# A change to a kernel

A Trainium2 kernel in raw Bass. Each change is traced through the code before it is run; then its result is given, and at the end why.

## The inputs

From the reference program:

~~~python
kernel_name = 'mk_decoder_preln_d2_seqx_r8_8f3ab1'
~~~

The reference program's inputs, by name, type and shape:

~~~text
x: float32 [32, 128, 128]
ctx_1024: float32 [32, 77, 128]
L0_attn_W_attn: float32 [128, 384]
L0_attn_b_attn: float32 [384]
L0_attn_W_proj: float32 [128, 128]
L0_attn_b_proj: float32 [128]
L0_xattn_ln1_w: float32 [128]
L0_xattn_ln1_b: float32 [128]
L0_xattn_ln2_w: float32 [128]
L0_xattn_ln2_b: float32 [128]
L0_xattn_Wq: float32 [128, 1024]
L0_xattn_Wkv: float32 [128, 2048]
L0_xattn_Wo: float32 [1024, 128]
L0_ffn_w_gate: float32 [384, 128]
L0_ffn_w_up: float32 [384, 128]
L0_ffn_w_down: float32 [128, 384]
L1_attn_w_qkv: float32 [384, 128]
L1_attn_w_out: float32 [128, 128]
L1_attn_b_out: float32 [128]
L1_xattn_Wq: float32 [128, 128]
L1_xattn_bq: float32 [128]
L1_xattn_Wkv: float32 [128, 256]
L1_xattn_bkv: float32 [256]
L1_xattn_Wproj: float32 [128, 128]
L1_xattn_bproj: float32 [128]
L1_ffn_gate_w: float32 [64, 128]
L1_ffn_gate_bias: float32 [64]
L1_ffn_eg_w: float32 [64, 64, 128]
L1_ffn_eu_w: float32 [64, 64, 128]
L1_ffn_ed_w: float32 [64, 128, 64]
L1_ffn_sg_w: float32 [128, 128]
L1_ffn_su_w: float32 [128, 128]
L1_ffn_sd_w: float32 [128, 128]
~~~

## The kernel

This version passes the check below. Parts that the changes do not touch are left out, as marked.

~~~python
from contextlib import ExitStack
import concourse.bass as bass
import numpy as np
from concourse import mybir
F32 = mybir.dt.float32
BF16 = mybir.dt.bfloat16
F32R = mybir.dt.float32r
I16 = mybir.dt.int16
U16 = mybir.dt.uint16
ALU = mybir.AluOpType
ACT = mybir.ActivationFunctionType
AX = mybir.AxisListType
B, T, C, L = 32, 128, 128, 77
H, D = 16, 8
HC, NC = 4, 4
# ... lines 16 to 21 left out
def wait(engine, semaphore, value):
    if isinstance(semaphore, Count):
        semaphore, value = semaphore.semaphore, value + semaphore.before
    if not isinstance(value, int) or value > 0:
        engine.wait_ge(semaphore, value)
# ... lines 27 to 36 left out
class Attention:
    def __init__(self, keys, cross, paired, first_value, split_weights, measures_context, causal, mask, wq, wk, wv, wo, bq, bk, bv, base):
        self.keys, self.cross, self.first_value, self.split_weights = keys, cross, first_value, split_weights
        self.paired, self.ahead = paired, 8 if paired else 6
# ... lines 41 to 45 left out
        self.q_rows = self.k_rows = self.ones = None
        self.s = self.earlier = self.later = None
    def queries(self, b, c):
# ... lines 49 to 57 left out
    def maxima(self, b):
        if self.paired:
            return self.q_pack[DATA:128, b // 2 % RING, :, b % 2, :]
        return self.q_pack[DATA:128, b % SLOTS, :, :]
    def wait_loaded(self, engine, b):
        if self.paired:
            wait(engine, self.s.loaded[b // 2 % SLOTS], 80 * (b // 2 // SLOTS) + 80)
        else:
            wait(engine, self.s.loaded[b % SLOTS], 80 * (b // SLOTS) + 80)
class Count:
    def __init__(self, semaphore, before):
        self.semaphore, self.before = semaphore, before
class AttentionSemaphores:
# ... lines 71 to 74 left out
    def __init__(self, sem, stage):
# ... lines 76 to 82 left out
        self.queries = count("queries", B)
        self.keys = count("keys", B)
        self.query_lows = count("query_lows", B)
        self.key_lows = count("key_lows", B)
        self.packed = count("packed", 48 * B)
        self.loaded = [Count(sem[f"loaded{k}"], (0, 20 * B, 30 * B)[stage]) for k in range(SLOTS)]
        self.valued = count("valued", B)
        self.values = count("values", B)
        self.widened = count("widened", B)
        self.scores = count("scores", NC * B)
        self.maxed = count("maxed", NC * B)
        self.max_t = count("max_t", B)
        self.max_s = count("max_s", B)
        self.scores_t = count("scores_t", NC * B)
# ... lines 97 to 106 left out
        self.updated = count("updated", B)
        self.measured = count("measured", B)
# ... lines 109 to 114 stand in the diff
DATA = HC * FED
SUM = D
def place(a, b):
    if not isinstance(b, int) or 0 <= b < B:
        return a, b
    if b >= B and a.later is not None:
# ... lines 121 to 124 left out
def over_sequences(body):
    for b in range(B):
        body(b, b % SLOTS)
# ... lines 128 to 131 left out
def attention_tensor(pe, nc, m, a, tail=None, in_gap=None):
    def transpose_inputs(a, q, v, maxima_before):
        s = a.s
        wait(pe, s.normed, q + 2)
        wait(pe, s.values, q)
        wait(pe, s.max_s, maxima_before)
        for k in range(2):
            last = nc.tensor.transpose(m.front[:, 128 * k:128 * k + 128], m.xn[:, k, :], m.ident[:])
        if a.cross:
            wait(pe, s.keys, q)
# ... lines 142 to 145 left out
    def ask(a, q):
        wait(pe, a.s.inputs_t, q + 2)
        wait(pe, a.s.keys, q)
        nc.tensor.matmul(m.asked[:, 0:256], a.wq, m.xt[:], start=True, stop=True)
    def key(a, q):
        n = 2 * a.columns
        nc.tensor.matmul(m.asked[:, 256:256 + n], a.wk, m.ct[:, 0:n] if a.cross else m.xt[:], start=True, stop=True)\
            .then_inc(a.s.keyed.semaphore, 2)
    def value(a, q, maxima_before):
        wait(pe, a.s.values, q)
        wait(pe, a.s.max_s, maxima_before)
# ... lines 157 to 165 left out
    def scores(a, b, u, c):
# ... lines 167 to 173 left out
        nc.tensor.matmul(bank.rearrange("p (h k) -> p h k", h=HC), a.queries(b, c)[0:DATA], a.keys_of_heads(b, c)[0:DATA],
                         start=a.mask is None, stop=True)\
            .then_inc(s.scores.semaphore, 1)
    def transpose_maxima(a, b, values_before):
        wait(pe, a.s.maxed, NC * b + NC)
        wait(pe, a.s.values, values_before)
        nc.tensor.matmul(m.front[DATA:128, 0:128], m.nmx[:, b % 2].rearrange("p h k c -> p (h k c)").bitcast(F32), m.ident[:],
                         start=True, stop=True)\
            .then_inc(a.s.max_t.semaphore, 1)
    def scores_t(a, b, u, c):
        s, j = a.s, NC * b + c
        if c == 0:
            wait(pe, s.max_s, b + 1)
        wait(pe, s.exped, j - 1)
        bank = m.flip[c % 2]
        for h in range(HC):
            last = nc.tensor.matmul(bank[0:a.keys, 128 * h:128 * h + 128], a.keys_of_head(b, c, h),
                                    a.queries(b, c), start=True, stop=True)
        last.then_inc(s.scores_t.semaphore, 1)
# ... lines 193 to 203 left out
    def transpose_sums(a, b):
        wait(pe, a.s.sums_s, b + 1)
        wait(pe, a.s.updated, b)
# ... lines 207 to 215 left out
    def body(b, u):
        before, front = place(a, b - 1), place(a, b - u % 2 + a.ahead)
        maxima_before = b + 2 - (B if front and front[0] is not a else 0)
        for c in range(NC):
# ... lines 220 to 247 left out
            if c == 3 and place(a, b + 2):
                owner, n = place(a, b + 2)
                done = b - u % 2 + a.ahead + 2 * (u % 2)
                transpose_maxima(owner, n, min(done, B) if isinstance(b, int) and a.later is None else done if owner is a else done - B)
            if tail is not None and isinstance(b, int):
                tail(b, c)
    def front(q, v, maxima_before):
        transpose_inputs(a, q, v, maxima_before)
# ... lines 256 to 261 stand in the diff
        front(2, 1, 0)
        pe.wait_ge(m.s.masks, m.masks_in)
        for c in range(NC):
            scores(a, 0, 0, c)
        transpose_maxima(a, 0, 4)
        front(4, 0, 1)
# ... lines 268 to 273 left out
        pe.wait_ge(m.s.sloped, 16 * SLOTS + 16)
# ... lines 275 to 284 left out
def attention_scalar(act, nc, m, a, rest_roots=None, tail=None, in_gap=None):
    def copy_inputs(a, q):
        wait(act, a.s.transposed, q + 2)
        wait(act, a.s.valued, q)
        if a.cross:
            nc.scalar.copy(m.ct[:, 0:2 * a.columns].rearrange("p (k t) -> p k t", k=2),
                           m.asked[:, 0:256].rearrange("p (k t) -> p k t", k=2)[:, :, 0:a.columns])
        nc.scalar.copy(m.xt[:], m.front[:, 0:256]).then_inc(a.s.inputs_t.semaphore, 2)
    def query(a, q, high):
        if high:
            nc.scalar.activation(m.q_hi[:], m.asked[:, 0:256], ACT.Identity, bias=a.bq, scale=float(D) ** -0.5)\
                .then_inc(a.s.queries.semaphore, 2)
        else:
            wait(act, a.s.keyed, q + 2)
            wait(act, a.s.packed, 48 * q)
            nc.scalar.activation(m.q_lo[:], m.asked[:, 0:256], ACT.Identity, bias=a.bq, scale=float(D) ** -0.5)
    def key(a, q, high):
        n = 2 * a.columns
        if high:
            nc.scalar.activation(m.k_hi[:, 0:n], m.asked[:, 256:256 + n], ACT.Identity, bias=a.bk, scale=1.0)\
                .then_inc(a.s.keys.semaphore, 2)
        else:
            nc.scalar.activation(m.k_lo[:, 0:n], m.asked[:, 256:256 + n], ACT.Identity, bias=a.bk, scale=1.0)
    def copy_maxima(a, b):
        wait(act, a.s.max_t, b + 1)
        nc.scalar.copy(a.maxima(b), m.front[DATA:128, 0:128].unsqueeze(1).broadcast_to([128 - DATA, NC, T]))\
            .then_inc(a.s.max_s.semaphore, 1)
    def exponentials(a, b, c):
        s, j = a.s, NC * b + c
        wait(act, s.scores_t, j + 1)
        wait(act, s.weighted, j - NC + 1)
        nc.scalar.activation(m.pt[0:a.keys, c, :, :].rearrange("p h t -> p (h t)"), m.flip[c % 2][0:a.keys, :],
                             ACT.Exp).then_inc(s.exped.semaphore, 1)
# ... lines 318 to 326 left out
    def body(b, u):
        before, front = place(a, b - 1), place(a, b - u % 2 + a.ahead)
        for c in range(NC):
            exponentials(a, b, c)
# ... lines 331 to 339 stand in the diff
                copy_inputs(*front)
            if c == 0 and u % 2 == 1 and front:
                query(*front, high=False)
            if c == 1 and u % 2 == 1 and front:
                query(*front, high=True)
                key(*front, high=False)
            if c == 2 and u % 2 == 1 and front:
                key(*front, high=True)
            if c == 3 and before:
# ... lines 349 to 361 stand in the diff
                copy_maxima(a, q // 2 - 1)
    over_sequences(body)
    if a.later is None:
        copy_sums(a, B - 1)
        if in_gap is not None:
# ... lines 367 to 370 left out
def attention_vector(dve, nc, m, a, link, rest_statistics=None, rest_norms=None, tail=None, in_gap=None):
    def normalise(a, q):
        wait(dve, a.s.transposed, q)
        for k in range(2):
            last = nc.vector.tensor_scalar(m.xn[:, k, :], tok(m.x, q + k), one(m.rstd, q + k), one(m.shift, q + k),
                                           ALU.mult, ALU.add)
        last.then_inc(a.s.normed.semaphore, 2)
    def values(a, q):
        wait(dve, a.s.valued, q + 2)
        if a.first_value:
            dst = m.v0[:, q:q + 2] if isinstance(q, int) else m.v0[:, bass.ds(q, 2)]
            nc.vector.tensor_copy(dst, m.front[:, 128:130])
        nc.vector.tensor_copy(two(a.v_store, q)[0:a.keys], m.front[0:a.keys, 256:512]).then_inc(a.s.values.semaphore, 2)
    def maxima(a, b, c):
        s, j = a.s, NC * b + c
        wait(dve, s.scores, j + 1)
        if c == 0:
            wait(dve, s.max_t, b - 1)
        nc.vector.tensor_reduce(m.nmx[:, b % 2, :, 0, c],
                                m.score[c % 2][:, 0:HC * a.columns].rearrange("p (h k) -> p h k", h=HC)[:, :, 0:a.keys],
                                AX.X, ALU.max, negate=True).then_inc(s.maxed.semaphore, 1)
    def heads_out(a, b):
# ... lines 393 to 398 left out
        nc.vector.tensor_tensor(m.o[:].rearrange("p (h d) -> p h d", d=D), sums[:, :, 0:D],
                                m.rs[:].unsqueeze(2).broadcast_to([128, H, D]), ALU.mult).then_inc(s.heads_out.semaphore, 1)
    def update(a, b):
        wait(dve, a.s.projected_out, b + 1)
        wait(dve, a.s.based, b + 1)
        nc.vector.tensor_tensor(tok(m.x, b), m.back[:, 128:256], tok(m.x, b), ALU.add)\
            .then_inc(a.s.updated.semaphore, 1)
    def statistics(a, b):
        wait(dve, a.s.updated, b + 1)
        nc.vector.bn_stats(m.stats[:, b, :] if isinstance(b, int) else
                           m.stats[:, bass.ds(b, 1), :].rearrange("p a k -> p (a k)"), tok(m.x, b))\
            .then_inc(a.s.measured.semaphore, 1)
    def context_statistics(b):
        dve.wait_ge(m.s.ctx_in, 16 * SLOTS)
        nc.vector.bn_stats(m.cstats[0:L, b, :] if isinstance(b, int) else
                           m.cstats[0:L, bass.ds(b, 1), :].rearrange("p a k -> p (a k)"),
                           tok(m.ctx, b)[0:L]).then_inc(m.s.stats, 1)
    def body(b, u):
        for c in range(NC):
# ... lines 418 to 420 left out
            if c == 1 and a.measures_context and exists(b - SLOTS):
                context_statistics(b - SLOTS)
            if c == 3 and a.measures_context and isinstance(b, int) and b >= B - SLOTS:
                context_statistics(b)
            if c == 1 and a.later is not None and isinstance(b, int) and b == B - a.ahead - 4:
# ... lines 426 to 437 stand in the diff
                normalise(*place(a, b + a.ahead + 2))
            if c == 1 and u % 2 == 1 and place(a, b - 1 + a.ahead):
                values(*place(a, b - 1 + a.ahead))
            if c < NC - 1 and place(a, b + 2):
                maxima(*place(a, b + 2), c + 1)
            elif c == NC - 1 and place(a, b + 3):
# ... lines 444 to 449 stand in the diff
        normalise(a, 2)
        if rest_statistics is not None:
            rest_statistics()
        values(a, 0)
        normalise(a, 4)
        if rest_norms is not None:
# ... lines 456 to 468 left out
    if a.later is None:
# ... lines 470 to 476 left out
        wait(dve, a.s.measured, B)
def attention_pool(pool, nc, m, a, fill_later=None, tail=None):
# ... lines 479 to 483 left out
    def query_lows(a, q):
        wait(pool, a.s.queries, q + 2)
        nc.gpsimd.tensor_tensor(m.q_lo[:], m.q_lo[:], m.q_hi[:].bitcast(F32), ALU.subtract)\
            .then_inc(a.s.query_lows.semaphore, 2)
    def key_lows(a, q):
        wait(pool, a.s.keys, q + 2)
        n = 2 * a.columns
        nc.gpsimd.tensor_tensor(m.k_lo[:, 0:n], m.k_lo[:, 0:n], m.k_hi[:, 0:n].bitcast(F32), ALU.subtract)\
            .then_inc(a.s.key_lows.semaphore, 2)
    def widen_values(a, b, u):
        wait(pool, a.s.values, b + 1)
        wait(pool, a.s.weighted, NC * (b - 1))
        nc.gpsimd.tensor_copy(m.vx[0:a.keys, u % 2, :, 0:D],
                              tok(a.v_store, b)[0:a.keys].rearrange("p (h d) -> p h d", d=D)).then_inc(a.s.widened.semaphore, 1)
# ... lines 498 to 502 left out
    def body(b, u):
# ... lines 504 to 533 left out
def attention_sync(sp, m, a, load_context=None, load_experts=None, load_more=None):
    def save(a, places, v):
        for src, rows, part in places:
            view = src[:] if src in (m.q_lo, m.k_lo) else src[:].bitcast(F32)
            sp.dma_start(rows[v, :, PART * part:PART * part + PART].rearrange("j r c t -> (r c) j t"),
                         view[:, 0:rows.shape[-1]]).then_inc(a.s.packed.semaphore, 16)
    def save_queries(a, q):
        v = q // 2 % 2
        wait(sp, a.s.query_lows, q + 2)
        if a.paired and q >= SLOTS:
            a.wait_loaded(sp, q - SLOTS)
        elif q == SLOTS:
            a.wait_loaded(sp, 0)
            a.wait_loaded(sp, 1)
        save(a, ((m.q_hi, a.q_rows, 0), (m.q_lo, a.q_rows, 1), (m.q_hi, a.q_rows, 2)), v)
    def save_keys(a, q):
        wait(sp, a.s.key_lows, q + 2)
        save(a, ((m.k_hi, a.k_rows, 0), (m.k_hi, a.k_rows, 1), (m.k_lo, a.k_rows, 2)), q // 2 % 2)
    def load_rows(a, b):
        s, u, v = a.s, b % SLOTS, b // 2 % 2
        wait(sp, s.packed, 96 * (b // 2) + 96)
        wait(sp, s.scores_t, NC * (b - SLOTS) + NC)
        at = 128 * (b % 2)
        sp.dma_start(a.q_pack[0:DATA, u, :, :].bitcast(F32),
                     a.q_rows[v].rearrange("j r c t -> (j r) c t")[:, :, at:at + 128]).then_inc(s.loaded[u].semaphore, 16)
        for j in range(HC):
            sp.dma_start(a.k_diag[FED * j:FED * j + FED, u, j, :, :].bitcast(F32),
                         a.k_rows[v, j, :, :, at:at + a.columns]).then_inc(s.loaded[u].semaphore, 16)
    def load_pair(a, p):
        s = a.s
        wait(sp, s.packed, 96 * p + 96)
        wait(sp, s.scores_t, NC * 2 * (p - RING + 1))
        sp.dma_start(a.q_pack[0:DATA, p % RING, :, :, :].rearrange("r c k t -> r (c k t)").bitcast(F32),
                     a.q_rows[p % 2].rearrange("j r c t -> (j r) (c t)")).then_inc(s.loaded[p % SLOTS].semaphore, 16)
        for j in range(HC):
            sp.dma_start(a.k_diag[FED * j:FED * j + FED, p % RING, j, :, :].bitcast(F32), a.k_rows[p % 2, j])\
                .then_inc(s.loaded[p % SLOTS].semaphore, 16)
    def body(b, u):
# ... lines 572 to 581 left out
    def by_sequences(b):
        if place(a, b + SLOTS):
            load_rows(*place(a, b + SLOTS))
        if b % 2 == 1 and place(a, b - 1 + a.ahead):
            save_queries(*place(a, b - 1 + a.ahead))
            save_keys(*place(a, b - 1 + a.ahead))
    def by_pairs(b):
        if b % 2 == 1 and place(a, b + a.ahead + 1) and place(a, b + a.ahead + 1)[0].cross:
            load_context(place(a, b + a.ahead + 1)[1])
        if b % 2 == 0 and place(a, b - 2 + a.ahead):
            save_queries(*place(a, b - 2 + a.ahead))
            save_keys(*place(a, b - 2 + a.ahead))
# ... lines 594 to 612 stand in the diff
    pool.wait_ge(s.raw[u], 16 + 8 * (k - u))
    nc.gpsimd.tensor_copy(m.w_hi[:, :, at], m.raw[:, u, :, :]).then_inc(s.split_hi, 1)
    pool.wait_ge(s.split_hi, k + 1)
    nc.gpsimd.tensor_tensor(m.w_lo[:, :, at], m.raw[:, u, :, :], m.w_hi[:, :, at].bitcast(F32),
                            ALU.subtract).then_inc(s.split, 1)
class WideSemaphores:
    def __init__(self, sem, stage):
# ... lines 620 to 628 left out
        self.queries = sem(f"{stage}_queries")
        self.scores = sem(f"{stage}_scores")
# ... lines 631 to 641 left out
        self.updated = sem(f"{stage}_updated")
        self.scaled = sem(f"{stage}_scaled")
        self.summed = sem(f"{stage}_summed")
        self.measured = sem(f"{stage}_measured")
# ... lines 646 to 658 left out
def wide_tensor(pe, nc, m, s, first):
# ... lines 660 to 671 left out
    def transpose_inputs(p, v, k, asked):
        pe.wait_ge(s.latents, 2 * p + 1)
        pe.wait_ge(s.contexts, 2 * p + 1)
        wait(pe, s.queries, asked)
        for part in range(2):
            last = nc.tensor.transpose(m.ask[:, 128 * part:128 * part + 128], m.kv[:, v, k, part, :], m.ident[:])
        last.then_inc(s.transposed, 1)
    def ask(p, v, c):
        wait(pe, s.queries, XC * p + c)
        if c == 0:
            pe.wait_ge(s.inputs_lo, p + 1)
        for h in range(2):
            last = in_parts(m.ask[:, 256 * h:256 * h + 256].rearrange("p (k t) -> p k t", k=2),
                            m.score_hi[:, 2 * c + h, :], m.score_lo[:, 2 * c + h, :],
                            m.kvt_hi[:, v, :, :], m.kvt_lo[:, v, :, :])
        last.then_inc(s.asked, 1)
    def scores(p, v, n):
        j, c, k = STEPS * p + n, n // 2, n % 2
        pe.wait_ge(s.queries, XC * p + c + 1)
        wait(pe, s.exped, j - 1)
        for h in range(2):
            last = nc.tensor.matmul(m.score[k][:, KP * h:KP * h + KW], m.qs[:, c % 2, h, k, :],
                                    m.kvt[:, v, k, 0:KW], start=True, stop=True)
        last.then_inc(s.scores, 1)
# ... lines 696 to 705 left out
    def weigh(p, v, n):
# ... lines 707 to 712 left out
        for part in range(2):
            keys = slice(256 * part, 256 * part + 256)
# ... lines 715 to 733 left out
    def body(p, v):
# ... lines 735 to 780 left out
    def run():
        pe.wait_ge(s.weight_lows, 8)
        pe.wait_ge(m.s.zeros, 6)
        over_pairs(body)
        weigh(PAIRS - 1, 1, STEPS - 1)
        project_out(PAIRS - 1, 1, XC - 1)
        transpose_output(PAIRS - 1, 0)
    return tail, second_scores, run
def wide_scalar(act, nc, m, s):
    def copy_inputs(p, v, k):
        act.wait_ge(s.transposed, 2 * p + k + 1)
        wait(act, s.scores, STEPS * (p - 1))
        nc.scalar.copy(m.kvt_hi[:, v, k, :], m.ask[:, 0:128])
        nc.scalar.copy(m.kvt[:, v, k, :], m.ask[:, 0:256]).then_inc(s.inputs_t, 1)
# ... lines 795 to 816 left out
    def body(p, v):
# ... lines 818 to 855 left out
    def run():
        over_pairs(body)
        copy_heads(PAIRS - 1, 1, XC - 1)
        copy_output(PAIRS - 1)
    return tail, first_exponentials, run
def wide_vector(dve, nc, m, s, first, link):
# ... lines 862 to 867 left out
    def normalise(p, i):
# ... lines 869 to 878 left out
    def maxima(p, v, n):
        j, k = STEPS * p + n, n % 2
        dve.wait_ge(s.scores, j + 1)
        nc.vector.tensor_reduce(m.nmax[:, k, 0:2],
                                m.score[k][:, 0:2 * KP].rearrange("p (h k) -> p h k", h=2)[:, :, 0:KW],
                                AX.X, ALU.max, negate=True).then_inc(s.maxed, 1)
# ... lines 885 to 935 left out
    def body(p, v):
# ... lines 937 to 992 left out
    def run():
# ... lines 994 to 1007 left out
def wide_pool(pool, nc, m, s, first):
# ... lines 1009 to 1041 left out
    def body(p, v):
# ... lines 1043 to 1059 left out
    def run():
        wait(pool, first.scores_t, NC * B)
        inputs(0, 0, 2)
        inputs(0, 0, 3)
        wait(pool, first.weighted, NC * B)
        nc.gpsimd.memset(m.pw[:, :, :, KW:256], 0.0).then_inc(m.s.zeros, 1)
        probabilities(0, 0, 0)
        probabilities(0, 0, 1)
        over_pairs(body)
    return tail, run
FI, FT = 384, 3
GB = 4
G = B // GB
QW, QN = GB * T, G
QMAX, WQMAX, QBLOCK = 32767.0, 7.0, 32
MAGIC = 1.5 * 2.0 ** 23
class FeedForwardSemaphores:
    def __init__(self, sem, stage):
        self.local_max = sem(f"{stage}_local_max")
        self.all_max = sem(f"{stage}_all_max")
        self.scaled = sem(f"{stage}_scaled")
# ... lines 1081 to 1097 left out
        self.updated = sem(f"{stage}_updated")
        self.measured = sem(f"{stage}_measured")
(SX, IX, SU, FU, SG, FG, S2, F2, SO, FO) = range(10)
QUANTISE_STEPS = 16
def quantise_weights(dve, nc, m, n):
    w, at, count = (m.wug, 0, 2 * FT * C // QBLOCK) if n < 8 else (m.wdn, 24, FI // QBLOCK)
    flat, blocks = w[:], w[:].rearrange("p (n k) -> p n k", k=QBLOCK)
# ... lines 1105 to 1123 left out
    else:
        last = nc.vector.tensor_tensor(blocks, blocks, s.unsqueeze(2).broadcast_to(wide), ALU.mult)
    last.then_inc(m.s.quantised, 1)
# ... lines 1127 to 1133 stand in the diff
            .then_inc(s.local_max, 1)
        dve.wait_ge(s.all_max, n + 1)
# ... lines 1136 to 1154 left out
    def group_max(g, t):
        dve.wait_ge(s.copied, 2 * FT * g + FT * (t + 1))
# ... lines 1157 to 1167 left out
    nc.vector.memset(m.tmp[:, 7:8], 0.0).then_inc(s.scaled, 1)
    scale_of(global_max(m.amax[:, 0:G], 2), col(SX), SU)
    nc.vector.tensor_scalar(m.tmp[:, 5:6], col(SG), 1.0 / 65536.0, None, ALU.mult).then_inc(s.scaled, 1)
# ... lines 1171 to 1189 left out
    nc.vector.tensor_scalar(m.tmp[:, 4:5], col(S2), col(SU), None, ALU.mult).then_inc(s.scaled, 1)
# ... lines 1191 to 1201 left out
    dve.wait_ge(s.scaled, 3)
    scale_of(global_max(m.amax[:, 3 * G:4 * G], 4), m.tmp[:, 4:5], SO)
    nc.vector.memset(m.tmp[:, 7:8], 0.0).then_inc(s.scaled, 1)
    def round_hidden(n):
        dve.wait_ge(s.sums, G + n + 1)
        wait(dve, s.hidden_out, n - 1)
        nc.vector.tensor_scalar(m.sig[:, n % 2, :], block(m.gate, n), MAGIC, None, ALU.subtract).then_inc(s.hidden, 1)
    def update(n):
        dve.wait_ge(s.hidden_out, n + 1)
        x = block_x(m, n)
        nc.vector.scalar_tensor_tensor(x, m.bank[n % 4][:], col(SO), x, ALU.mult, ALU.add).then_inc(s.updated, 1)
    def statistics(n):
        dve.wait_ge(s.updated, n + 1)
        for b in range(GB * n, GB * n + GB):
            nc.vector.bn_stats(m.stats[:, b, :], tok(m.x, b)).then_inc(s.measured, 1)
    round_hidden(0)
    for n in range(G):
        if n + 1 < G:
# ... lines 1220 to 1228 stand in the diff
    col = lambda k: m.scal[:, k:k + 1]
    def copy_inputs(g):
        act.wait_ge(s.transposed, g + 1)
        wait(act, s.projected, 2 * FT * (g - 1))
        nc.scalar.activation(m.rqt[:, g % 2, :], m.bank[6][:], ACT.Identity, bias=m.magic[:, 1:2]).then_inc(s.rounded_t, 1)
    def copies(g):
        for t in range(2 * FT):
            act.wait_ge(s.projected, 2 * FT * g + t + 1)
            at = g * BW + t % FT * QW
            nc.scalar.copy((m.up if t < FT else m.gate)[:, at:at + QW], m.bank[t][:]).then_inc(s.copied, 1)
# ... lines 1239 to 1243 left out
    def sigmoid(n):
        act.wait_ge(s.gates, n + 1)
        wait(act, s.rounded_sigmoids, n - 1)
        nc.scalar.activation(m.sig[:, n % 2, :], m.g16[:, n % 3, :], ACT.Sigmoid, scale=col(SG)).then_inc(s.sigmoids, 1)
    def round_up(n):
        nc.scalar.activation(block(m.up16, n), block(m.up, n), ACT.Identity, scale=col(FU)).then_inc(s.ups, 1)
    def rounding_sum(n, k):
        nc.scalar.activation(block(m.gate, n), block(m.gate, n), ACT.Identity, bias=m.magic[:, 0:1], scale=col(k))\
            .then_inc(s.sums, 1)
# ... lines 1253 to 1259 left out
    act.wait_ge(s.scaled, 1)
    round_gate(0)
    for n in range(G):
# ... lines 1263 to 1265 left out
        if n == 1:
            act.wait_ge(s.scaled, 2)
        if n % 2 == 1:
            round_up(n // 2)
    act.wait_ge(s.scaled, 3)
    diagonals = m.k_diag1[:].rearrange("p u h c t -> p (u h c) t")
    def fill(n):
        return nc.scalar.copy(diagonals[:, RING * n:RING * n + RING, :],
                              m.blocks[:, RING * n:RING * n + RING].unsqueeze(2).broadcast_to([128, RING, 2 * T]))
    act.wait_ge(s.ups, G // 2)
    for n in range(G):
        rounding_sum(n, F2)
# ... lines 1278 to 1290 stand in the diff
                            m.wug[:, t * 128:t * 128 + 128], m.ident[:])
    for t in range(FT):
# ... lines 1293 to 1295 left out
    def transpose_inputs(g):
        pe.wait_ge(s.input_sums, g + 1)
        wait(pe, s.rounded_t, g)
        for q in range(GB):
            last = nc.tensor.transpose(m.bank[6][:, q * 128:q * 128 + 128], m.rq[:, g % 2, q * 128:q * 128 + 128],
                                       m.ident[:])
        last.then_inc(s.transposed, 1)
    def group(g):
        pe.wait_ge(s.rounded_t, g + 1)
        for t in range(2 * FT):
            wait(pe, s.copied, 2 * FT * (g - 1) + t + 1)
# ... lines 1307 to 1314 left out
    pe.wait_ge(s.copied, 2 * FT * G)
    def down(n):
        pe.wait_ge(s.hidden, n + 1)
        wait(pe, s.updated, n - 3)
        for q in range(GB):
            for t in range(FT):
                last = nc.tensor.matmul(m.bank[n % 4][:, q * 128:q * 128 + 128],
                                        m.sig[:, n % 2, t * QW + q * 128:t * QW + q * 128 + 128],
                                        m.wdn_t[:, t * 128:t * 128 + 128], start=t == 0, stop=t == FT - 1)
# ... lines 1324 to 1329 stand in the diff
        nc.gpsimd.partition_all_reduce(m.gmax[:, n:n + 1], m.lmax[:, n:n + 1], 128,
                                       bass.bass_isa.ReduceOp.max).then_inc(s.all_max, 1)
# ... lines 1332 to 1335 left out
class ExpertSemaphores:
    def __init__(self, sem, stage):
# ... lines 1338 to 1343 left out
        self.scores = sem(f"{stage}_scores")
# ... lines 1345 to 1358 left out
        self.updated = sem(f"{stage}_updated")
def moe_tensor(pe, nc, m, s):
    def transpose_inputs(g):
        pe.wait_ge(s.normed, g + 1)
        for q in range(GB):
            last = nc.tensor.transpose(m.misc[:, q * 128:q * 128 + 128], m.xg[:, q, :], m.ident[:])
        last.then_inc(s.x_t, 1)
# ... lines 1366 to 1405 left out
    def body(g, u):
        before, after = group_exists(g - 1), group_exists(g + 1)
# ... lines 1408 to 1439 left out
def moe_scalar(act, nc, m, s):
    def copy_inputs(g):
        act.wait_ge(s.x_t, g + 1)
        wait(act, s.x_lo, g)
        nc.scalar.copy(m.xf[:], m.misc[:]).then_inc(s.x_f, 1)
# ... lines 1445 to 1465 left out
    def body(g, u):
        before, after = group_exists(g - 1), group_exists(g + 1)
# ... lines 1468 to 1489 left out
def moe_vector(dve, nc, m, s):
    def normalise(g):
        wait(dve, s.x_t, g)
        for q in range(GB):
            b = GB * g + q
            last = nc.vector.tensor_scalar(m.xg[:, q, :], tok(m.x, b), one(m.rstd, b), one(m.shift, b),
                                           ALU.mult, ALU.add)
        last.then_inc(s.normed, 1)
# ... lines 1498 to 1504 left out
        at = ROUTE_STEPS * g + n
# ... lines 1506 to 1585 left out
    def body(g, u):
        before, after = group_exists(g - 1), group_exists(g + 1)
# ... lines 1588 to 1608 left out
def moe_pool(pool, nc, m, s):
# ... lines 1610 to 1619 left out
    def body(g, u):
# ... lines 1621 to 1630 left out
def moe_sync(sp, m, s, out, x_view):
# ... lines 1632 to 1648 left out
    def body(g, u):
# ... lines 1650 to 1663 left out
def inverse_root(nc, m, s, link, n, value, out, p, at=slice(0, B)):
# ... lines 1665 to 1672 left out
def variances(nc, m, s, link, stats, p=128, at=slice(0, B)):
    st, t0, t1, var = stats[0:p, at], m.t0[0:p, at], m.t1[0:p, at], m.var[0:p, at]
    link(nc.vector.tensor_tensor(t0, st[:, :, 1], st[:, :, 4], ALU.subtract))
    link(nc.vector.tensor_tensor(t0, t0, t0, ALU.mult))
    link(nc.vector.tensor_tensor(t1, st[:, :, 2], st[:, :, 5], ALU.add))
    link(nc.vector.tensor_scalar(t1, t1, 1.0 / C, None, ALU.mult))
    link(nc.vector.scalar_tensor_tensor(var, t0, 0.25, t1, ALU.mult, ALU.add))
    nc.vector.tensor_scalar(m.vare[0:p, at], var, EPS, None, ALU.add).then_inc(s.to_root, 1)
def norms(nc, m, s, link, n, stats, rstd, shift, p=128, at=slice(0, B)):
    st, t0 = stats[0:p, at], m.t0[0:p, at]
    inverse_root(nc, m, s, link, n, m.vare[0:p, at], rstd[0:p, at], p, at)
    link(nc.vector.tensor_tensor(t0, st[:, :, 1], st[:, :, 4], ALU.add))
    link(nc.vector.scalar_tensor_tensor(shift[0:p, at], t0, -0.5, rstd[0:p, at], ALU.mult, ALU.mult))
def norm_vector(nc, m, s, link, n, stats, rstd, shift, p=128):
    variances(nc, m, s, link, stats, p)
    norms(nc, m, s, link, n, stats, rstd, shift, p)
def renorm_begin(nc, m, s, link, at):
    t0, rstd = m.t0[:, at], m.rstd[:, at]
# ... lines 1691 to 1735 left out
def root_scalar(act, nc, m, s, n, p=128, at=slice(0, B)):
    act.wait_ge(s.to_root, n)
    nc.scalar.activation(m.root[0:p, at], m.vare[0:p, at], ACT.Sqrt).then_inc(s.rooted, 1)
def program(nc, io, out):
    arena = ExitStack()
    with arena:
# ... lines 1742 to 1752 left out
        m.stats = sb("stats", [128, B, 6])
        m.cstats = sb("cstats", [128, B, 6])
        m.rstd = sb("rstd", [128, B])
        m.shift = sb("shift", [128, B])
# ... lines 1757 to 1760 left out
        m.root = sb("root", [128, B])
# ... lines 1762 to 1769 left out
        m.c.root = sb("c_root", [128, B])
# ... lines 1771 to 1793 left out
        m.blocks = sb("blocks", [128, RING * H])
# ... lines 1795 to 1861 left out
        m.sp = sb("sp", [128, GB * E])
        m.sq = sb("sq", [128, GB * E])
        with ExitStack() as part:
# ... lines 1865 to 1873 left out
            m.kvt_lo = over("kvt_lo", [128, 2, 2, T], F32R)
            m.qs = over("qs", [128, 2, 2, 2, T])
            m.ew = over("ew", [128, 2, 2, KW])
        with ExitStack() as part:
            over = placer(part)
            m.sig = over("sig", [128, 2, FT * QW])
            m.rq = over("rq", [128, 2, 512])
            m.rqt = over("rqt", [128, 2, 512])
            m.wug_t = over("wug_t", [128, 2 * FT * C])
            m.wdn_t = over("wdn_t", [128, FI])
            m.up16 = over("up16", [128, FT * B * T], I16)
        with ExitStack() as part:
            over = placer(part)
            m.xg = over("xg", [128, GB, C])
            m.xf = over("xf", [128, 512])
            m.x_hi = over("x_hi", [128, 2, 512], F32R)
# ... lines 1890 to 1911 left out
        m.q_hi = sb("q_hi", [128, 2 * T], F32R)
        m.q_lo = sb("q_lo", [128, 2 * T])
        m.k_hi = sb("k_hi", [128, 2 * T], F32R)
        m.k_lo = sb("k_lo", [128, 2 * T])
        m.xt = sb("xt", [128, 2 * T])
        m.ct = sb("ct", [128, 2 * T])
        m.vx = sb("vx", [128, 2, H, ROWS])
        m.pt = sb("pt", [128, NC, HC, T])
        m.nmx = sb("nmx", [128, 2, HC, 2, NC], F32R)
# ... lines 1921 to 1933 left out
        m.score, m.flip, m.front = bank[0:2], bank[2:4], bank[6]
        m.mix, m.ask, m.out, m.products = bank[4:6], bank[6], bank[7], bank[7]
# ... lines 1936 to 1941 left out
        m.s.scaled = sem("all_scaled")
# ... lines 1943 to 1946 left out
        m.s.wide_in = sem("all_wide_in")
        m.s.ctx_in = sem("all_ctx_in")
        m.s.stats = sem("all_stats")
# ... lines 1950 to 1953 left out
        m.s.zeros = sem("all_zeros")
        m.s.route = sem("all_route")
        m.s.stored = sem("all_stored")
        m.es.split_hi, m.es.split = sem("experts_split_hi"), sem("experts_split")
        m.es.raw = [sem("experts_raw0"), sem("experts_raw1")]
# ... lines 1959 to 1964 stand in the diff
            keys=T, cross=False, paired=False, first_value=False, split_weights=False, measures_context=True,
            causal=True, mask=lambda c: m.alibi[:, 512 * c:512 * c + 512],
            wq=m.w0[:, 0:128], wk=m.w0[:, 128:256], wv=m.w0[:, 256:384], wo=m.w0o[:],
            bq=col(0), bk=col(1), bv=col(2), base=m.bases[:, 0, :])
        attn1 = Attention(
            keys=T, cross=False, paired=True, first_value=True, split_weights=False, measures_context=False,
# ... lines 1971 to 1973 left out
        cross = Attention(
            keys=L, cross=True, paired=True, first_value=False, split_weights=True, measures_context=False, causal=False, mask=None,
            wq=m.w4q[:], wk=m.w4kv[:, 0:128], wv=m.w4kv[:, 128:256], wo=m.w4o[:],
            bq=col(3), bk=col(4), bv=col(5), base=m.bases[:, 2, :])
        attn0.s, attn1.s, cross.s = s0, s3, s4
        attn1.later, cross.earlier = cross, attn1
        stages = (attn0, m.k_diag0, m.q_pack0, m.v_store0), (attn1, m.k_diag1, m.q_pack1, m.v_store1), \
                 (cross, m.k_diag2, m.q_pack2, m.v_store2)
        for n, (a, a.k_diag, a.q_pack, a.v_store) in enumerate(stages):
            a.q_rows, a.k_rows = (nc.dram_tensor(f"{side}_rows{n}", (2, HC, FED, NC, 2 * columns), F32, kind="Internal").ap()
# ... lines 1984 to 2011 left out
        with nc.Block() as block:
# ... lines 2013 to 2063 left out
            def _(pool):
# ... lines 2065 to 2073 left out
                def clear_values(before):
                    nc.gpsimd.memset(m.vx[:], 0.0).then_inc(m.s.zeros, 1)
                    pool.wait_ge(m.s.zeros, before + 1)
                    nc.gpsimd.memset(m.vx[:, :, :, SUM:SUM + 1], 1.0).then_inc(m.s.zeros, 1)
# ... lines 2078 to 2083 left out
                for part in m.s.loaded:
                    pool.wait_ge(part, 16)
                tail, run_wide = wide_pool(pool, nc, m, s1, s0)
# ... lines 2087 to 2095 stand in the diff
                attention_pool(pool, nc, m, cross)
                split_experts(pool, nc, m, m.es, B, 0)
                moe_pool(pool, nc, m, s5)
            @block.scalar
            def _(act):
# ... lines 2101 to 2103 left out
                for u in range(2):
                    last = nc.scalar.copy(m.k_diag0[:, u, :, :, :].rearrange("p h c t -> p (h c) t"),
                                          m.blocks[:, 0:H].unsqueeze(2).broadcast_to([128, H, T]))
                last.then_inc(m.s.filled, 1)
                root_scalar(act, nc, m, m.s, 1, at=slice(0, per))
                act.wait_ge(m.s.scaled, 1)
                tail, first_exponentials, run_wide = wide_scalar(act, nc, m, s1)
                attention_scalar(act, nc, m, attn0, lambda: root_scalar(act, nc, m, m.s, 2, at=slice(per, B)),
                                 tail, first_exponentials)
# ... lines 2113 to 2122 stand in the diff
                link = Chain(dve, m.s.chain)
                def first_statistics(b):
                    nc.vector.bn_stats(m.stats[:, b, :], tok(m.x, b)).then_inc(m.s.stats, 1)
                def rest_statistics():
# ... lines 2127 to 2130 left out
                    dve.wait_ge(m.s.stats, B)
# ... lines 2132 to 2137 left out
                dve.wait_ge(m.s.stats, per)
# ... lines 2139 to 2145 left out
                link(nc.vector.tensor_scalar(m.cols[:, 3:4], m.cols[:, 3:4], float(D) ** -0.5, None, ALU.mult))
                nc.vector.memset(m.tmp[:, 7:8], 0.0).then_inc(m.s.scaled, 1)
                tail, first_maxima, run_wide = wide_vector(dve, nc, m, s1, s0, link)
# ... lines 2149 to 2159 stand in the diff
                pe.wait_ge(m.s.zeros, 4)
                tail, second_scores, run_wide = wide_tensor(pe, nc, m, s1, s0)
# ... lines 2162 to 2169 stand in the diff
def constants():
    eye = np.eye(128, dtype=np.float32)
    at = np.arange(T)
    rel = (at[None, :] - at[:, None]).astype(np.float32)
    slope = 2.0 ** -np.arange(1, H + 1, dtype=np.float32)
# ... lines 2175 to 2179 left out
    blocks = np.zeros((128, RING, HC, NC), np.float32)
# ... lines 2181 to 2233 left out
~~~

## The check

Each version is built for the chip and then run in the instruction-level simulator with its race detector on. The run must end, and the outputs must be finite and agree with the reference within bounds. A version can fail by a data race, a semaphore race, a deadlock, NaN or inf, wrong values, a read of memory that it has not written, or a refusal by the build. The simulator fills memory that was never written with NaN and refuses most reads of bytes that still belong to an earlier tile. The race detector takes semaphore waits and drains, with what follows from them, as order. Queue order serves between TensorE's matmuls and transposes, except in the row-tile case below; on another engine it does not order a compute instruction's write after an earlier compute instruction's read, whatever the distance. It also counts as data races, when nothing orders them, two engines on one PSUM bank and 32-partition quadrant, reads included; two matmuls from different row tiles of one tiling mode into one bank and quadrant; and two Pool instructions in which different Q7 cores both read or both write the same 16 partitions, the cores being counted from each operand's start partition. A wait on an engine's compute instruction covers its earlier compute instructions. Most reads of SBUF or PSUM bytes last written under another tensor's name are refused, padding included.

## Change 1, to the kernel above

~~~diff
--- before.py
+++ after.py
@@ -109,6 +109,7 @@
 SLOTS = 4
 RING = 3
 FIRST, SECOND = slice(0, B // 2), slice(B // 2, B)
+EARLY, REST = slice(0, 8), slice(8, B)
 PARTS, PART = 3, 8
 ROWS = 32
 FED = PARTS * PART
@@ -256,6 +257,26 @@
         ask(a, q)
         key(a, q)
         value(a, q, maxima_before)
+    def opening(n):
+        if n in (3, 5):
+            transpose_inputs(a, n - 3, (n - 3) // 2, 0)
+        if n in (4, 6):
+            ask(a, n - 4)
+            key(a, n - 4)
+            value(a, n - 4, 0)
+    def run():
+        front(4, 0, 0)
+        for b in range(2):
+            for c in range(NC):
+                scores(a, b, b, c)
+            wait(pe, a.s.max_s, b)
+            transpose_maxima(a, b, 6)
+        front(6, 1, 2)
+        scores(a, 2, 2, 0)
+        scores_t(a, 0, 0, 0)
+        over_sequences(body)
+    if a.earlier is None and a.paired:
+        return opening, run
     if a.earlier is None:
         pe.wait_ge(m.s.weights, m.weights_in)
         front(0, 0, 0)
@@ -331,9 +352,9 @@
             if c == 0 and place(a, b + 1) and not (b == 0 and a.earlier is None):
                 copy_maxima(*place(a, b + 1))
             if c == 1 and a.later is not None and isinstance(b, int) and b == B - a.ahead - 4:
-                root_scalar(act, nc, m, m.s, 11, at=FIRST)
+                root_scalar(act, nc, m, m.s, 12, at=FIRST)
             if c == 2 and a.earlier is not None and isinstance(b, int) and b == 1:
-                root_scalar(act, nc, m, m.s, 12, at=SECOND)
+                root_scalar(act, nc, m, m.s, 13, at=SECOND)
             if c == 0 and before:
                 copy_sums(*before)
             if c == 1 and u % 2 == 0 and front:
@@ -349,13 +370,31 @@
                 copy_heads(*before)
             if tail is not None and isinstance(b, int):
                 tail(b, c)
-    if a.earlier is None:
+    def front(q):
+        for high in (False, True):
+            query(a, q, high)
+        for high in (False, True):
+            key(a, q, high)
+    def opening():
+        root_scalar(act, nc, m, m.s, 10, at=EARLY)
+        copy_inputs(a, 0)
+        front(0)
+        copy_inputs(a, 2)
+        front(2)
+        copy_inputs(a, 4)
+        root_scalar(act, nc, m, m.s, 11, at=REST)
+        nc.scalar.activation(m.c.root[:, 0:H], m.blocks[:, 0:H], ACT.Exp)
+        front(4)
+        copy_maxima(a, 0)
+        copy_maxima(a, 1)
+        copy_inputs(a, 6)
+        front(6)
+    if a.earlier is None and a.paired:
+        opening()
+    elif a.earlier is None:
         for q in range(0, a.ahead, 2):
             copy_inputs(a, q)
-            for high in (False, True):
-                query(a, q, high)
-            for high in (False, True):
-                key(a, q, high)
+            front(q)
             if q == 0 and rest_roots is not None:
                 rest_roots()
             if q in (2, 4):
@@ -426,12 +465,12 @@
                 wait(dve, a.s.measured, B // 2)
                 variances(nc, m, m.s, link, m.stats, at=FIRST)
             if c == 3 and a.later is not None and isinstance(b, int) and b == B - a.ahead - 4:
-                norms(nc, m, m.s, link, 11, m.stats, m.rstd, m.shift, at=FIRST)
+                norms(nc, m, m.s, link, 12, m.stats, m.rstd, m.shift, at=FIRST)
             if c == 1 and a.earlier is not None and isinstance(b, int) and b == 1:
                 wait(dve, a.earlier.s.measured, B)
                 variances(nc, m, m.s, link, m.stats, at=SECOND)
             if c == 1 and a.earlier is not None and isinstance(b, int) and b == 2:
-                norms(nc, m, m.s, link, 12, m.stats, m.rstd, m.shift, at=SECOND)
+                norms(nc, m, m.s, link, 13, m.stats, m.rstd, m.shift, at=SECOND)
             if c == 2 and place(a, b - 1):
                 heads_out(*place(a, b - 1))
             if c == 3 and u % 2 == 0 and place(a, b + a.ahead + 2):
@@ -444,6 +483,33 @@
                 maxima(*place(a, b + 3), 0)
             if tail is not None and isinstance(b, int):
                 tail(b, c)
+    def opening(n):
+        if n == 2:
+            dve.wait_ge(m.fs.measured, 8)
+            variances(nc, m, m.s, link, m.stats, at=EARLY)
+        if n == 3:
+            nc.vector.memset(m.nmx[:, :, :, 1, :].bitcast(F32), 1.0)
+            norms(nc, m, m.s, link, 10, m.stats, m.rstd, m.shift, at=EARLY)
+            normalise(a, 0)
+        if n in (5, 7):
+            values(a, n - 5)
+            normalise(a, n - 3)
+    def run():
+        dve.wait_ge(m.fs.measured, B)
+        variances(nc, m, m.s, link, m.stats, at=REST)
+        values(a, 4)
+        normalise(a, 6)
+        for c in range(NC):
+            maxima(a, 0, c)
+        norms(nc, m, m.s, link, 11, m.stats, m.rstd, m.shift, at=REST)
+        for c in range(NC):
+            maxima(a, 1, c)
+        values(a, 6)
+        normalise(a, 8)
+        maxima(a, 2, 0)
+        over_sequences(body)
+    if a.earlier is None and a.paired:
+        return opening, run
     if a.earlier is None:
         nc.vector.memset(m.nmx[:, :, :, 1, :].bitcast(F32), 1.0)
         normalise(a, 0)
@@ -594,19 +660,31 @@
         if b % 2 == 1 and place(a, b + 2 * RING - 1):
             owner, n = place(a, b + 2 * RING - 1)
             load_pair(owner, n // 2)
-    if a.earlier is None:
+    def save_highs_first(q):
+        v = q // 2 % 2
+        wait(sp, a.s.queries, q + 2)
+        save(a, ((m.q_hi, a.q_rows, 0), (m.q_hi, a.q_rows, 2)), v)
+        wait(sp, a.s.keys, q + 2)
+        save(a, ((m.k_hi, a.k_rows, 0), (m.k_hi, a.k_rows, 1)), v)
+        wait(sp, a.s.query_lows, q + 2)
+        save(a, ((m.q_lo, a.q_rows, 1),), v)
+        wait(sp, a.s.key_lows, q + 2)
+        save(a, ((m.k_lo, a.k_rows, 2),), v)
+    if a.earlier is None and a.paired:
+        for p in range(2):
+            save_highs_first(2 * p)
+            load_pair(a, p)
+        save_queries(a, SLOTS)
+        save_keys(a, SLOTS)
+        load_pair(a, 2)
+    elif a.earlier is None:
         for p in range(2):
             save_queries(a, 2 * p)
             save_keys(a, 2 * p)
-            if a.paired:
-                load_pair(a, p)
-            else:
-                load_rows(a, 2 * p)
-                load_rows(a, 2 * p + 1)
+            load_rows(a, 2 * p)
+            load_rows(a, 2 * p + 1)
         save_queries(a, SLOTS)
         save_keys(a, SLOTS)
-        if a.paired:
-            load_pair(a, 2)
     over_sequences(body)
 def split_experts(pool, nc, m, s, k, u):
     at = slice(k * 128, k * 128 + 128) if isinstance(k, int) else bass.ds(k * 128, 128)
@@ -1127,7 +1205,7 @@
 BW = FT * QW
 def block(t, n):
     return t[:, n * BW:(n + 1) * BW]
-def ffn_vector(dve, nc, m, s, link):
+def ffn_vector(dve, nc, m, s, link, opening):
     col = lambda k: m.scal[:, k:k + 1]
     def global_max(parts, n):
         nc.vector.tensor_reduce(m.lmax[:, n:n + 1], parts, AX.X, ALU.max, apply_absolute_value=True)\
@@ -1220,9 +1298,9 @@
             round_hidden(n + 1)
         if n > 0:
             statistics(n - 1)
+        opening(n)
         update(n)
     statistics(G - 1)
-    dve.wait_ge(s.measured, B)
 def block_x(m, n):
     return m.x[:, n * GB * C:(n + 1) * GB * C]
 def ffn_scalar(act, nc, m, s):
@@ -1278,13 +1356,15 @@
         if n < G // 2:
             round_up(G // 2 + n)
         fill(n)
-    act.wait_ge(s.scaled, 4)
     act.wait_ge(s.ups, G)
     for n in range(G):
-        rounding_sum(n, FO)
         last = fill(G + n)
     last.then_inc(m.s.zeros, 1)
-def ffn_tensor(pe, nc, m, s):
+    nc.scalar.activation(m.c.root[:, 0:H], m.blocks[:, 0:H], ACT.Sqrt)
+    act.wait_ge(s.scaled, 4)
+    for n in range(G):
+        rounding_sum(n, FO)
+def ffn_tensor(pe, nc, m, s, opening):
     pe.wait_ge(m.s.quantised, QUANTISE_STEPS)
     for t in range(2 * FT):
         nc.tensor.transpose(m.bank[t // 4][:, (t % 4) * 128:(t % 4) * 128 + 128],
@@ -1324,6 +1404,7 @@
         last.then_inc(s.hidden_out, 1)
     for n in range(G):
         down(n)
+        opening(n)
 def ffn_pool(pool, nc, m, s):
     for n in range(5):
         pool.wait_ge(s.local_max, n + 1)
@@ -1959,6 +2040,7 @@
         shared = {n: sem(f"attention_{n}") for n in AttentionSemaphores.NAMES}
         s0, s3, s4 = (AttentionSemaphores(shared, n) for n in range(3))
         s1, s2, s5 = WideSemaphores(sem, "wide"), FeedForwardSemaphores(sem, "ffn"), ExpertSemaphores(sem, "moe")
+        m.fs = s2
         s4.copied = [sem("cross_copied0"), sem("cross_copied1")]
         col = lambda k: m.cols[:, k:k + 1]
         attn0 = Attention(
@@ -2087,9 +2169,8 @@
                 attention_pool(pool, nc, m, attn0, tail=tail)
                 run_wide()
                 pool.wait_ge(m.s.wide_in, m.wide_loads)
+                clear_values(6)
                 ffn_pool(pool, nc, m, s2)
-                pool.wait_ge(s2.updated, G)
-                clear_values(7)
                 pool.wait_ge(m.s.zeros, 9)
                 attention_pool(pool, nc, m, attn1, fill_later)
                 wait(pool, s3.scores_t, NC * B)
@@ -2113,10 +2194,9 @@
                 run_wide()
                 root_scalar(act, nc, m, m.s, 9)
                 ffn_scalar(act, nc, m, s2)
-                root_scalar(act, nc, m, m.s, 10)
                 attention_scalar(act, nc, m, attn1)
                 attention_scalar(act, nc, m, cross)
-                root_scalar(act, nc, m, m.s, 13)
+                root_scalar(act, nc, m, m.s, 14)
                 moe_scalar(act, nc, m, s5)
             @block.vector
             def _(dve):
@@ -2149,11 +2229,11 @@
                 attention_vector(dve, nc, m, attn0, link, rest_statistics, rest_norms, tail, first_maxima)
                 run_wide()
                 norm_vector(nc, m, m.s, link, 9, m.stats, m.rstd, m.shift)
-                ffn_vector(dve, nc, m, s2, link)
-                norm_vector(nc, m, m.s, link, 10, m.stats, m.rstd, m.shift)
-                attention_vector(dve, nc, m, attn1, link)
+                opening, run_attention = attention_vector(dve, nc, m, attn1, link)
+                ffn_vector(dve, nc, m, s2, link, opening)
+                run_attention()
                 attention_vector(dve, nc, m, cross, link)
-                norm_vector(nc, m, m.s, link, 13, m.stats, m.rstd, m.shift)
+                norm_vector(nc, m, m.s, link, 14, m.stats, m.rstd, m.shift)
                 moe_vector(dve, nc, m, s5)
             @block.tensor
             def _(pe):
@@ -2162,8 +2242,9 @@
                 attention_tensor(pe, nc, m, attn0, tail, second_scores)
                 run_wide()
                 pe.wait_ge(m.s.wide_in, m.wide_loads)
-                ffn_tensor(pe, nc, m, s2)
-                attention_tensor(pe, nc, m, attn1)
+                opening, run_attention = attention_tensor(pe, nc, m, attn1)
+                ffn_tensor(pe, nc, m, s2, opening)
+                run_attention()
                 attention_tensor(pe, nc, m, cross)
                 pe.wait_ge(m.es.split, B + 1)
                 moe_tensor(pe, nc, m, s5)
~~~

### Trace

1. The hunks in order.
- Hunk 1: adds slices `EARLY` (0:8) and `REST` (8:32).
- PE: adds `opening(n)` and `run()` for attn1, touching `front` (bank 6), `asked`, score and flip banks, and the attention semaphores.
- ACT: root numbers 11/12 become 12/13. A new opening uses roots 10 and 11, and a dummy Exp writes `m.c.root`.
- DVE: same renumbering, plus `opening(n)` and `run()`. These touch `stats`, `vare`, `rstd`, `shift`, `nmx`, `xn` and `v_store1`.
- SP: `save_highs_first` for q = 0 and 2. The same six DMAs go out in another order on `packed`.
- FFN: `opening` is called inside the down loops. The wait for `measured` B moves. ACT runs all fills before the FO sums and adds a dummy Sqrt.
- `m.fs = s2`.
- Pool: `clear_values(6)` before `ffn_pool`, and the wait for `s2.updated` G goes away.
- Top level: root 13 becomes 14, and the calls are rearranged.

2. Root numbers. DVE raises `to_root` in the order 10 (n=2, EARLY), 11 (run, REST), 12 (FIRST), 13 (SECOND), 14. ACT calls 10, 11, 12, 13, 14 in that order. `norms` 10 comes at n=3 and `norms` 11 after variances 11, with none skipped. The slices of `vare`, `t0` and `var` are 0:8 and 8:32, which are disjoint. This closes.

3. Are eight statistics available at n=2? The loop does `statistics(n - 1)` before `opening(n)`. n=1 gives 4 and n=2 gives 8, so `dve.wait_ge(m.fs.measured, 8)` is met by sequences 0 to 7. In `run`, `statistics(G - 1)` has brought the count to 32 before the wait for B.

4. `m.s.zeros`. Wide leaves 6. The old order was fill 7, memset 8, ones 9. Now the memset makes 7, the wait is for 7, ones makes 8 and the fill makes 9. Could the fill meet the wait for 7? The fill follows `act.wait_ge(s.scaled, 3)`, and scaling needs `all_max`. That comes from `partition_all_reduce`, which Pool issues only after its wait for 7 passes. So the fill cannot come first. Pool's `wait_ge(m.s.zeros, 9)` is met only after the fill.

5. First trips of PE against DVE.
- DVE n=3: `round_hidden(4)`, `norms` 10, `normalise(0)` (normed 2), then `update(3)`, which needs `hidden_out` 4.
- PE: `down(3)` needs hidden 4, given at DVE n=2. `opening(3)` then waits normed 2. There is no circle, because `norms` 10 waits only on ACT. ACT has no later dependency before root 10: it finishes its sums from `scaled` 4.
- PE n=4: `down(4)` needs hidden 5 (DVE n=3). `ask(0)` waits inputs_t 2 from ACT `copy_inputs(0)`. `key` gives keyed 2 and `value` gives valued 2.

6. Middle trips.
- DVE n=5: `values(0)` waits valued 2, and `normalise(2)` waits transposed 2. PE `down(5)` needs hidden 6 from DVE n=4, and `opening(5)` needs normed 4 and values 2.
- PE `opening(6)`: `ask(2)` waits inputs_t 4 and keys 2, both from ACT work that needs transposed 4, valued 2, keyed 2 and packed 0 before it.
- DVE n=7: `values(2)` waits valued 4, and `normalise(4)` waits transposed 4. PE `down(7)` needs hidden 8 from DVE n=6. The FFN ends without needing `packed` 96, so SP cannot block it.

7. The run parts.
- PE `front(4, 0, 0)`: normed 6 and values 4 are met. `ask(4)` needs inputs_t 6 and keys 4. Keys 4 comes from ACT `front(2)`, which waits packed 96. SP reaches 96 through queries, keys, then Pool's lows; Pool waits for zeros 9 before them.
- DVE `values(4)` waits valued 6. `normalise(6)` uses EARLY's `rstd` for 6 and 7. `maxima(0, c)` then follows PE's scores.
- PE `transpose_maxima(a, 0, 6)` needs maxed 4 and values 6.
- ACT does root 11 and `front(4)` (packed 192, from SP's q=2), then `copy_maxima(a, 0)`. Root 11 was posted before maxima 0.
- For b=1 PE waits max_s 1. DVE `maxima(1, c)` follows `norms` 11, whose root ACT ran earlier.
- `front(6, 1, 2)` needs normed 8, values 6 and max_s 2. ACT's `copy_maxima(a, 1)` precedes `copy_inputs(a, 6)`, which matches. `values(6)`, `normalise(8)` and `maxima(2, 0)` follow, the last fed by `scores(a, 2, 2, 0)`.

8. Hand-over to the body. At b=0 DVE normalises b+10, at b=1 it takes values 8, and ACT copies inputs 8. The pre-loop leaves normalise up to 9, values up to 7 and inputs up to 7. The body skips `copy_maxima` for b=0 with `earlier is None`, and maxima 0 and 1 are already done. The counts join.

9. PSUM banks. `down(n)` uses bank n%4. `front` is bank 6; its FFN readers ended before `pe.wait_ge(s.copied, 2 * FT * G)`, as `group` had waited on `rounded_t`. Do scores into banks 0 and 1 meet `update(4)` or `update(5)`? PE has waited normed 6, raised at DVE n=7 after updates up to 6, and a wait covers earlier instructions. `scores_t(a, 0, 0, 0)` uses bank 2, whose `update(6)` is also covered. Bank 3's `update(7)` precedes `values(4)`, which `transpose_maxima` waits on. Within bank 6, transposes wait `values` ≥ q, values matmuls follow `inputs_t` through `ask`, and maxima wait values 6. These are semaphores on the engine instructions themselves, which the Trainium skill's PSUM page requires when guarding by bank.

10. SP's new order. q_hi is saved after `queries`, k_hi after `keys`, and the lows after their Pool counts. Can `packed` 96 be met by DMAs of q=2? Those wait for `queries` 4, and ACT's `query` for q=2 waits packed 96 first. Six DMAs of 16 make 96, so only the full count passes, as the Trainium skill's DMA page demands. `load_pair` waits 96p+96. It also overwrites k_diag1 only after the fills, since `queries` is an ACT increment later than them.

11. Dummy activations. `m.blocks` is written long before. `m.c.root` is written by Sqrt, then Exp. Between them ACT waits to_root 11, raised by DVE after it waited for ACT's root 10, so the writes are ordered. The operands are SBUF fp32 and legal. Sqrt on `blocks` yields values nobody reads here.

12. Same-engine hazards on DVE. `norms` reads stats and ends in linked operations, so later `bn_stats` on those rows is ordered. The `nmx` memset precedes `maxed`, on which PE waits.

13. Dropped PE waits (`weights`, `masks`, `sloped`) are absolute values that PE already passed in attn0, and `wide_in` stays.

14. Overlays. Do `q_hi`, `xt`, `vx`, `q_pack1` or `v_store1` share bytes with `sig`, `gate` or `up16`? `up16` and `up` are dead before n=2, but `sig` and `gate` live until n=6 or 7. The placer and the lines that place `gate`, `q_pack1` and `v_store1` are left out. The repeated clear of `vx` shows that something may overwrite it, perhaps wide's `pw`. The printed lines do not decide this, and no fault follows from them.

15. Weighing. Every printed wait chain closes. The riskiest new access is writing attention buffers and bank 6 while the FFN's down loop runs. The bank side closes at PE's waits for `normed` and `values`. The SBUF side rests on unseen placement and is the remaining risk, as a race or a foreign-byte read. The forecast is a pass.

Verdict before the run: it passes the check (chance of passing: 68 in 100).

### Result

The version failed with a data race.

~~~text
RaceCondition: Single-core race (core 0)
WRITE(vx) without proper synchronization with prior op READ(pw) which is PE instruction #6297, but this WRITE is only synchronized with PE instructions through #6284.
Prior Instruction I-27813 :  PE Matmult wait:S[wide_prob_lows]>=253 out=[dt.float32@bank2_set:[[512, 128], [1, 128]]] in=[dt.float32@ident_set:[[128, 128], [1, 128]], dt.float32@pw_set:[[1024, 128], [1, 128]]] start_tensor_calc=True stop_tensor_calc=True is_transpose=True tile_size=(128, 128) tile_position=(0, 0) 
Current Instruction I-3108 :  PL Memset wait:S[all_wide_in]>=240 out=[dt.float32@vx_set:[[1024, 128], [1, 1024]]] mode=Const constant=0  update:S[all_zeros]++1
~~~

## Trying a fix

Step 14 names `vx` and wide's `pw` as possible sharers but finds no fault. The message shows that they share bytes. The Pool memset of `vx` (I-3108), whose own wait is `all_wide_in` 240, is ordered only after PE instructions through #6284. A PE transpose, #6297 (I-27813, waiting `wide_prob_lows` 253), still reads `pw`. The change deleted `pool.wait_ge(s2.updated, G)` and put `clear_values(6)` before `ffn_pool`. `wide_loads` counts loads, and the wait for it orders none of PE's reads of `pw`. The repair must supply the end of PE's wide reads. DVE raises `local_max` only in `ffn_vector`, after `run_wide` and norm 9, which need the last wide projection and statistics. Waiting for its first increment supplies that order. Clearing after `ffn_pool` would lose step 4's order of `zeros` against the fill.

~~~diff
--- before.py
+++ after.py
@@ -2170,4 +2170,5 @@
                 run_wide()
                 pool.wait_ge(m.s.wide_in, m.wide_loads)
+                pool.wait_ge(s2.local_max, 1)
                 clear_values(6)
                 ffn_pool(pool, nc, m, s2)
~~~

PE's transposes of `pw` precede the projections that DVE awaited before its first `local_max`, so the memset follows them. The second `local_max` needs `all_max` 1, which Pool issues after this wait, so neither a circle nor a semaphore race arises. The `zeros` counts stay 7, 8 and 9. The remaining risk is hidden placement: `vx` or another opening buffer may share bytes with live feed-forward tensors, and that race would now show. A pass is somewhat likelier. Chance of passing: 66 in 100.

The patched version failed with a data race.

~~~text
RaceCondition: Single-core race (core 0)
WRITE(xt) without proper synchronization with prior op READ(sig) which is PE instruction #6478, but this WRITE is only synchronized with PE instructions through #6475.
Prior Instruction I-28082 :  PE Matmult out=[dt.float32@bank0_set:[[512, 128], [1, 128]]] in=[dt.float32@wdn_t_set+256:[[384, 128], [1, 128]], dt.float32@sig_set+1024:[[3072, 128], [1, 128]]] start_tensor_calc=False stop_tensor_calc=True tile_size=(128, 128) tile_position=(0, 0) 
Current Instruction I-7840 : ACT TensorCopy out=[dt.float32@xt_set:[[256, 128], [1, 256]]] in=[dt.float32@bank6_set:[[512, 128], [1, 256]]]  update:S[attention_inputs_t]+=2
~~~

### A second try, on top of the first

The first fault is gone. A second now shows: `xt` shares bytes with live `sig`. PE matmul #6478 (I-28082), `down(4)` with `t` 2, reads `sig`. ACT's `copy_inputs(0)` (I-7840) writes `xt` and is ordered only through PE #6475, the transposes of `opening(3)`. Two matmuls stand between them. The read at `sig` element 1024 is byte 4096, where `xt` begins after four 1 KiB buffers. So `vx` likely lies over `sig` too, and clearing it early would fail next. ACT, and Pool's clear, must follow PE's last `sig` read. ACT now waits `hidden_out` G. PE asks and DVE `values` then move to `run`, or a circle forms. Early norms, two normalisations and one transpose stay. Pool again waits `updated` G, where `zeros` holds the fill's 7.

~~~diff
--- before.py
+++ after.py
@@ -259,11 +259,11 @@
         value(a, q, maxima_before)
     def opening(n):
-        if n in (3, 5):
-            transpose_inputs(a, n - 3, (n - 3) // 2, 0)
-        if n in (4, 6):
-            ask(a, n - 4)
-            key(a, n - 4)
-            value(a, n - 4, 0)
+        if n == 3:
+            transpose_inputs(a, 0, 0, 0)
     def run():
+        ask(a, 0)
+        key(a, 0)
+        value(a, 0, 0)
+        front(2, 1, 0)
         front(4, 0, 0)
         for b in range(2):
@@ -378,4 +378,5 @@
     def opening():
         root_scalar(act, nc, m, m.s, 10, at=EARLY)
+        act.wait_ge(m.fs.hidden_out, G)
         copy_inputs(a, 0)
         front(0)
@@ -492,10 +493,12 @@
             norms(nc, m, m.s, link, 10, m.stats, m.rstd, m.shift, at=EARLY)
             normalise(a, 0)
-        if n in (5, 7):
-            values(a, n - 5)
-            normalise(a, n - 3)
+        if n == 5:
+            normalise(a, 2)
     def run():
         dve.wait_ge(m.fs.measured, B)
         variances(nc, m, m.s, link, m.stats, at=REST)
+        values(a, 0)
+        values(a, 2)
+        normalise(a, 4)
         values(a, 4)
         normalise(a, 6)
@@ -2170,7 +2173,7 @@
                 run_wide()
                 pool.wait_ge(m.s.wide_in, m.wide_loads)
-                pool.wait_ge(s2.local_max, 1)
-                clear_values(6)
                 ffn_pool(pool, nc, m, s2)
+                pool.wait_ge(s2.updated, G)
+                clear_values(7)
                 pool.wait_ge(m.s.zeros, 9)
                 attention_pool(pool, nc, m, attn1, fill_later)
~~~

`hidden_out` 8 puts every `sig` and `wdn_t` read before ACT's first attention write. No circle forms: PE's loop needs only `normed` 2, ACT then gives inputs_t 2, PE gives valued 2, DVE gives values 2, and `front(2, 1, 0)` finds normed 4. `zeros` goes 7, 8, 9 as in the passing kernel. The risk left is a hidden overlap of `xn`, or a bank or placement clash in the unprinted lines. A pass is likelier than not. Chance of passing: 77 in 100.

The patched version passed the check.

The run bears out ACT's wait on `hidden_out` G and Pool's return to `updated` G together; the patched version was not run on a chip. The first try's wait on `local_max` had already removed the race on `pw`. No run isolates the return to `updated` G, whose need rests on a guess that `vx` overlies `sig`. "where `xt` begins" at byte 4096 is also an inference, since the placer is left out. The patch takes back the early clear and the early queries, keys and values, and keeps the early norms, two normalisations and the transposes of the first pair. "one transpose" is false: `for k in range(2)` issues two. "needs only `normed` 2" omits `down`'s waits on `hidden` and `updated`.

## Why change 1 failed

The deciding rule is the check's: waits order a write after another engine's read only if, directly or through other engines' waits, they reach the reading instruction or a later one on its engine, and bytes shared under two names count. The Trainium skill's architecture overview calls unsynchronised engines on one memory a real hazard. Before the change `pool.wait_ge(s2.updated, G)` protected the clear of `vx`, since `updated` G came from `hidden_out`, a PE increment long after the wide stage. The waits on `local_max` in `ffn_pool` also stood before the clear, and the first try shows that the first of them is enough against `pw`. So it was the move of the clear ahead of `ffn_pool`, together with the dropped wait, that opened the first race; dropping the wait alone would not have.

The second fault follows the same rule on another pair. The wait on `transposed` covers the PE work up to `opening(3)` and nothing that PE issues afterwards. Later calls of `down` still read `sig` while ACT writes `xt`. Before the change, attention's first ACT copies waited on PE transposes that followed the whole down loop.

A chip may transpose zeros in place of probabilities in the first fault (not run).

The trace in hindsight. Step 14 went wrong. It wrote "perhaps wide's `pw`" and said rightly that the printed lines do not decide the placement, but then concluded that "no fault follows from them", without asking which wait holds Pool back from PE's last reads of `pw`. The printed `run` of `wide_pool` gave a hint: `wait(pool, first.weighted, NC * B)` stands directly before `nc.gpsimd.memset(m.pw[:, :, :, KW:256], 0.0)`, a wait for the readers of `vx` that makes sense if `pw` lies over it. The passing kernel then cleared `vx` again, only after `updated` G.

Step 1 listed the removed wait, but step 4 judged `clear_values(6)` by the semaphore count alone. That count was right; the memory ordering went unchecked. Step 14 also looked only at FFN buffers as live, though the memset now ran before any FFN wait on Pool and so could meet the tail of the wide stage.

Step 15's "Every printed wait chain closes" speaks only of waits that are there and cannot show that one is missing. Its "riskiest new access", writes to attention buffers during the FFN's down loop, was a real fault: the first try's run showed it for `xt` and `sig`, once the earlier race was gone. Step 14 had asked about that very pair. Steps 14 and 15 left both as placement questions, yet the forecast stayed a pass.

To carry over. When a write to a reused SBUF buffer is moved earlier, whether or not a wait is dropped with it, list the last reads and writes of every earlier tenant of those bytes, and find what still orders the moved write after each, directly or through other engines' waits. A correct semaphore count does not show this.
